# A change to a kernel

A Trainium2 kernel in raw Bass. Each change is traced through the code before it is run; then its result is given, and at the end why.

## The inputs

From the reference program:

~~~python
kernel_name = 'mk_flamingo_gated_d1_seqx_r4_c8a348'
~~~

The reference program's inputs, by name, type and shape:

~~~text
x: float32 [4, 512, 256]
ctx_1024: float32 [4, 512, 256]
g_xattn: float32 [1]
g_ffn: float32 [1]
L0_xattn_wq: float32 [1024, 256]
L0_xattn_wk: float32 [1024, 256]
L0_xattn_wv: float32 [1024, 256]
L0_xattn_wo: float32 [256, 1024]
L0_ffn_shared_up: float32 [2, 128, 256]
L0_ffn_shared_down: float32 [2, 256, 128]
L0_ffn_routed_up: float32 [16, 128, 256]
L0_ffn_routed_down: float32 [16, 256, 128]
L0_ffn_router_w: float32 [16, 256]
~~~

## The kernel

This version passes the check below. Parts that the changes do not touch are left out, as marked.

~~~python
from contextlib import ExitStack
import numpy as np
from concourse import mybir
F32 = mybir.dt.float32
F32R = mybir.dt.float32r
ALU = mybir.AluOpType
ACT = mybir.ActivationFunctionType
AX_X = mybir.AxisListType.X
P = 128
B, L, D = 4, 512, 256
H, DH, W = 16, 64, 64
QUAD = 32
ROPE_BASE = 10000.0
KC = D // P
TT = L // P
G = 4
GD = G * DH
GROUPS = H // G
UNITS = B * GROUPS
CHUNKS = UNITS * G
NS, NR, TOPK = 2, 16, 4
NE = NS + NR
SENT = 8 - TOPK
EPS = 1e-5
SCALE = float(DH) ** -0.5
MASKED = -1e30
PIECE = KC * D
WPIECES = 4 * GROUPS
RAW = 4
WARM_UP = 3
BUFS = 4
ORDER = [("k", 0), ("v", 0), ("q", 0), ("k", 1), ("q", 1), ("v", 1), ("q", 2), ("k", 2), ("v", 2), ("y", 0),
         ("q", 3), ("k", 3), ("v", 3), ("y", 1), ("y", 2), ("y", 3)]
PIECE_OF = {name: i for i, name in enumerate(ORDER)}
LO_ON_V = (0, 1, 2, 4, 6, 7, 8, 10, 12, 14, 16, 18, 20)
OPENED = 5
CLOSING = 61
WEIGHT_STEPS = {5: 9, 6: 10, 7: 11, 8: 12, 9: 13, 11: 14, 13: 15, 41: 16, 45: 17, 49: 18, 51: 19, 53: 20, 55: 21}
PRELOADED = 4
def products(stationary, moving):
    (sh, sl), (mh, ml) = stationary, moving
    return ((sh, mh), (sh, ml), (sl, mh))
def build(nc, x_d, ctx_d, gx_d, gf_d, w_d, e_d, rw_d, cos_d, sin_d, mask_d, ident_d, out_d):
    with ExitStack() as ctx:
        def sb(name, shape, dt=F32):
            return ctx.enter_context(nc.sbuf_tensor(name, shape, dt))
        def sem(name):
            return ctx.enter_context(nc.semaphore(name))
# ... lines 49 to 52 left out
        xTh = [sb(f"xTh{i}", [P, KC, L], F32R) for i in range(2)]
        xTl = [sb(f"xTl{i}", [P, KC, L], F32R) for i in range(2)]
        craw = sb("craw", [P, KC, L])
        cos = sb("cos", [P, L])
        sin = sb("sin", [P, L])
# ... lines 58 to 82 left out
        gate_bc = arena[:, 0:NR * L].rearrange("p (e n) -> p e n", e=NR)
# ... lines 84 to 86 left out
        pT = sb("pT", [P, 4, TT, P])
# ... lines 88 to 92 left out
        act_g = sneg_a[:, :, :, :].rearrange("p a t c -> p a (t c)")
        act_f = prob[:, :, :, :].rearrange("p a t c -> p a (t c)")
# ... lines 95 to 104 left out
        gT = craw[0:QUAD, 0, :]
        logits = craw[:, 1, 0:TT * QUAD].rearrange("p (t e) -> p t e", t=TT)
        gate = craw[:, 1, TT * QUAD:2 * TT * QUAD].rearrange("p (t e) -> p t e", t=TT)
        gT_d = nc.dram_tensor("gate_scratch", (B, NR, L), F32).ap()
        ring = [ctx.enter_context(nc.psum_tensor(f"ring{i}", [P, 2, L], F32)) for i in range(2)]
        psS = [ctx.enter_context(nc.psum_tensor(f"psS{i}", [P, TT, P], F32)) for i in range(2)]
        psT = ctx.enter_context(nc.psum_tensor("psT", [P, TT, P], F32))
        psO = ctx.enter_context(nc.psum_tensor("psO", [P, L], F32))
        in_x = [sem(f"in_x{b}") for b in range(B)]
        in_x0 = [sem(f"in_x0_{half}") for half in range(2)]
        in_ctx = sem("in_ctx")
        in_ctx0 = [sem(f"in_ctx0_{kc}") for kc in range(KC)]
        in_raw = [sem(f"in_raw{i}") for i in range(RAW)]
        in_ident, in_rope = sem("in_ident"), sem("in_rope")
        in_const = sem("in_const")
        idle_set = sem("idle_set")
        pool_init = sem("pool_init")
# ... lines 122 to 125 left out
        c_hi, c_lo = sem("c_hi"), sem("c_lo")
# ... lines 127 to 129 left out
        ln_norm = sem("ln_norm")
        xT_pe, xT_hi, xT_lo = sem("xT_pe"), sem("xT_hi"), sem("xT_lo")
# ... lines 132 to 139 left out
        p_pe, p_out = sem("p_pe"), sem("p_out")
        oT_pe, oT_hi, oT_lo = sem("oT_pe"), sem("oT_hi"), sem("oT_lo")
        y_pe, y_out = sem("y_pe"), sem("y_out")
        dve_link, pool_link = sem("dve_link"), sem("pool_link")
        r_pe, r_sub, r_exp = sem("r_pe"), sem("r_sub"), sem("r_exp")
        gT_out, gT_dram = sem("gT_out"), sem("gT_dram")
        xn_turned, x1_turned = sem("xn_turned"), sem("x1_turned")
        gate_in = [sem(f"gate_in{i}") for i in range(NR)]
        up_pe, f_gelu, f_mul = sem("up_pe"), sem("f_gelu"), sem("f_mul")
        f_hi, f_lo, down_pe = sem("f_hi"), sem("f_lo"), sem("down_pe")
        z_out, out_done = sem("z_out"), sem("out_done")
        def slot(i):
            return i if i < NE else i - NE
        def expert_piece(e):
            return WPIECES + e
# ... lines 155 to 185 left out
        experts = [(b, e) for b in range(B) for e in range(NE)]
        N = len(experts)
        after = {n: [] for n in range(N + 2)}
        for e in range(NS + PRELOADED, NE):
            after[e - PRELOADED].append(("w", expert_piece(e)))
        for b in range(B - 1):
            for e, kind in ((3, "stat"), (4, "norm_a"), (4, "norm_b")):
                after[b * NE + e].append((kind, B + b + 1))
            for quarter in range(4):
                after[b * NE + 5 + quarter].append(("turn", 4 * (b + 1) + quarter))
            for e, kind in ((9, "xhi"), (10, "xlo"), (11, "r"), (12, "rexp"), (13, "pick_a"), (14, "pick_b"),
                            (15, "gT")):
                after[b * NE + e].append((kind, b + 1))
            after[b * NE + 15] += [("spread", 4 * (b + 1) + quarter) for quarter in range(4)]
        for b in range(B):
            for quarter, e in enumerate((9, 12, 16, 17)):
                after[b * NE + e].append(("back", 4 * b + quarter))
            after[b * NE + NE + 1].append(("z", b))
        in_ring = ("xT", "q", "k", "v", "y", "r")
# ... lines 205 to 210 left out
        def banks(job):
            if job in ring_at:
                r = ring[ring_at[job] % 2]
                return [r[:, 0, :], r[:, 1, :]]
            return [psT[:, :, :].rearrange("p t c -> p (t c)"),
                    psO[:, :]]
        def both_banks(job):
            return ring[ring_at[job] % 2]
        def rotated(kind, u, pair=1):
            if kind == "k":
                return 2 * u + pair + 1
            return pair + 1 if u == 0 else u + 2
        def joined(kind, u, pair=1):
            return 2 * u + pair + 1 if kind == "k" or u < 2 else u + 3
        def rotations(kind, u):
            if kind == "k" or u == 0:
                return [(rotated(kind, u, pair), slice(pair, pair + 1)) for pair in range(2)]
            return [(rotated(kind, u), slice(0, 2))]
        def released(job):
            kind, n = job
            return {"xT": (xT_lo, n + 1), "q": (qk_mul[0], rotated("q", n)), "k": (qk_mul[1], rotated("k", n)),
                    "v": (v_out, n + 1), "y": (y_out, n + 1),
                    "r": (r_sub, n + 1)}[kind]
        def fillings(u):
            return u // 2 + 1
        def side(j):
            return 0 if j < B else (j - B) % 2
        def wait_w_lo(eng, i):
            on_v = sum(n <= i for n in LO_ON_V)
            if i in LO_ON_V:
                eng.wait_ge(w_lo_v, on_v)
            else:
                eng.wait_ge(w_lo_p, i + 1 - on_v)
        def wait_slot_free(eng, i):
            if i >= NE:
                kind, g = ORDER[slot(i)]
                eng.wait_ge(y_pe if kind == "y" else v_pe, (B - 1) * GROUPS + g + 1)
        def gated_parts(n):
            if n < NS:
                return xTh[1][:, n, :], xTl[1][:, n, :]
            return oTh[:, n % 2, :], oTl[:, n % 2, :]
        def sums(b, kc):
            if b % 2:
                return ring[1][:, kc, :]
            return psS[kc][:, :, :].rearrange("p t c -> p (t c)")
        def z_of(b):
            return x[:, b, :, :].rearrange("p t d -> p (t d)").rearrange("p (k n) -> p k n", k=KC)
# ... lines 258 to 260 left out
        def _(sp):
            def load_piece(i):
                if i >= RAW:
                    sp.wait_ge(w_hi, i - RAW + 1)
                    wait_w_lo(sp, i - RAW)
                src = w_d[i] if i < WPIECES else e_d[i - WPIECES]
                sp.dma_start(raw[:, i % RAW, :], src).then_inc(in_raw[i % RAW], 16)
            def load_ctx(b):
                sp.wait_ge(c_lo, b + 1)
                sp.dma_start(craw[:, :, :], ctx_d[b]).then_inc(in_ctx, 16)
            def shift_values(u):
                sp.wait_ge(v_out, u + 1)
                sp.dma_start(v_sh[W:P, u % 2, :, :], v_al[0:W, u % 2, :, :]).then_inc(v_in[u % 2], 16)
                sp.dma_start(v_sh[0:W, u % 2, 1:TT, :],
                             v_al[W:P, u % 2, 0:TT - 1, :]).then_inc(v_in[u % 2], 16)
            def spread_gates(n):
                b, quarter = divmod(n, 4)
                if quarter == 0:
                    sp.wait_ge(gT_out, b + 1)
                    sp.dma_start(gT_d[b], gT[0:NR, :]).then_inc(gT_dram, 16)
                    sp.wait_ge(gT_dram, 16 * (b + 1))
                for r in range(quarter * NR // 4, (quarter + 1) * NR // 4):
                    if b:
                        sp.wait_ge(f_mul, (b - 1) * NR + r + 1)
                    elif r == 0:
                        sp.wait_ge(qk_rot[0], joined("q", UNITS - 1))
                        sp.wait_ge(qk_rot[1], joined("k", UNITS - 1))
                    elif r == 4:
                        sp.wait_ge(s_pe, CHUNKS)
                        sp.wait_ge(s_exp, CHUNKS)
                    sp.dma_start(gate_bc[:, r, :],
                                 gT_d[b, r].partition_broadcast(P)).then_inc(gate_in[r], 16)
            load_piece(0)
            for kc in range(KC):
                sp.dma_start(craw[:, kc, :], ctx_d[0][:, kc, :]).then_inc(in_ctx0[kc], 16)
            for half in range(2):
                part = slice(2 * half, 2 * half + 2)
                sp.dma_start(x[:, 0, part, :], x_d[0][:, part, :]).then_inc(in_x0[half], 16)
            load_piece(1)
            sp.dma_start(ident[:, :], ident_d).then_inc(in_ident, 16)
            load_piece(2)
            sp.dma_start(cos[:, :], cos_d).then_inc(in_rope, 16)
            sp.dma_start(sin[:, :], sin_d).then_inc(in_rope, 16)
            load_piece(3)
            for dst, src in ((mask[:, :, :], mask_d), (rw[:, :, :], rw_d),
                             (gates_in[:, 0:1], gx_d.partition_broadcast(P)),
                             (gates_in[:, 1:2], gf_d.partition_broadcast(P))):
                sp.dma_start(dst, src).then_inc(in_const, 16)
            def store(b):
                for i in range(4):
                    part = slice(i % 2 * (L // 2), (i % 2 + 1) * (L // 2))
                    sp.wait_ge(z_out, 4 * b + i + 1)
                    sp.dma_start(out_d[b][:, i // 2, part], z_of(b)[:, i // 2, part]).then_inc(out_done, 16)
            def do(job):
                kind, n = job
                if kind == "w" and n + RAW < WPIECES + NE:
                    load_piece(n + RAW)
                elif kind == "q" and n % GROUPS == 0 and n // GROUPS + 1 < B:
                    b = n // GROUPS + 1
                    sp.dma_start(x[:, b, :, :], x_d[b]).then_inc(in_x[b], 16)
                    load_ctx(b)
                elif kind == "v":
                    shift_values(n)
                elif kind == "spread":
                    spread_gates(n)
                elif kind == "z":
                    store(n)
# ... lines 328 to 340 left out
        def _(pool):
            links = [0]
            def link(ins):
                links[0] += 1
                ins.then_inc(pool_link, 1)
                pool.wait_ge(pool_link, links[0])
# ... lines 347 to 352 left out
            def rotate_q(n):
                part = swap[:, 0, :, :]
                pool.wait_ge(qk_swap[0], rotated("q", n))
                link(pool.tensor_tensor(part, part, sin[:, :].unsqueeze(1).to_broadcast(part.shape),
                                        ALU.mult))
                pool.wait_ge(qk_mul[0], rotated("q", n))
                pool.tensor_tensor(qT[:, n % 2, :, :], qT[:, n % 2, :, :], part,
                                   ALU.add).then_inc(qk_rot[0], 1)
            def rotate_pair(i, n, pair):
                part = swap[:, i, pair, :]
                dst = (qT, kT)[i][:, n % 2, pair, W * i:W * i + L]
                pool.wait_ge(qk_swap[i], rotated("qk"[i], n, pair))
                link(pool.tensor_tensor(part, part, sin[:, :], ALU.mult))
                pool.wait_ge(qk_mul[i], rotated("qk"[i], n, pair))
                pool.tensor_tensor(dst, dst, part, ALU.add).then_inc(qk_rot[i], 1)
            def divide(c):
                pool.wait_ge(s_inv, c + 1)
                pool.tensor_tensor(prob[:, c % BUFS, :, :], prob[:, c % BUFS, :, :],
                                   rinv[:, c % BUFS, :].unsqueeze(2).to_broadcast([P, TT, P]),
                                   ALU.mult).then_inc(s_norm, 1)
            def do(job):
                kind, n = job
                if kind == "w" and n not in LO_ON_V:
                    pool.wait_ge(w_hi, n + 1)
                    pool.tensor_tensor(wl[:, slot(n), :], raw[:, n % RAW, :],
                                       wh[:, slot(n), :].bitcast(F32),
                                       ALU.subtract).then_inc(w_lo_p, 1)
                elif kind == "ctx":
                    pool.wait_ge(c_hi, n + 2)
                    pool.tensor_tensor(xTl[1][:, :, :], craw[:, :, :], xTh[1][:, :, :].bitcast(F32),
                                       ALU.subtract).then_inc(c_lo, 1)
                elif kind == "stat":
                    pool.wait_ge(ln_stat, n + 1)
                    if n:
                        pool.wait_ge(ln_norm, n)
                    power = pool.tensor_tensor(rstd[:, :], vare[:, :], mhalf[:, :], ALU.pow)
                    if n == 0:
                        power.then_inc(ln_rstd, 1)
                        return
                    link(power)
                    pool.tensor_tensor(shift[:, :], nmean[:, :], rstd[:, :], ALU.mult).then_inc(ln_rstd, 1)
            do(("stat", 0))
            pool.wait_ge(ln_norm, 1)
            do(("w", 3))
            pool.wait_ge(in_rope, 32)
            rotate_pair(1, 0, 0)
            rotate_pair(1, 0, 1)
            rotate_pair(0, 0, 0)
            rotate_pair(0, 0, 1)
# ... lines 402 to 427 left out
        def _(act):
            def round_bank_pair(dst, job, ready, done):
                act.wait_ge(ready, job[1] + 1)
                two = banks(job)
                if job in ring_at:
                    act.activation(dst[:, :, :], both_banks(job)[:, :, :], ACT.Copy).then_inc(done, 1)
                else:
                    act.activation(dst[:, 0, :], two[0], ACT.Copy)
                    act.activation(dst[:, 1, :], two[1], ACT.Copy).then_inc(done, 1)
            def gelu(n):
                act.wait_ge(up_pe, n + 1)
                if n >= 2:
                    act.wait_ge(f_lo, n - 1)
                act.activation(act_g[:, n % 2, :], ring[0][:, n % 2, :],
                               ACT.Gelu).then_inc(f_gelu, 1)
            def round_gated(n):
                b, e = experts[n]
                if e < NS:
                    act.wait_ge(f_gelu, n + 1)
                else:
                    act.wait_ge(f_mul, b * NR + e - NS + 1)
                if n < NS:
                    act.wait_ge(v_pe, UNITS)
                elif n < NS + 2:
                    act.wait_ge(y_pe, UNITS)
                else:
                    act.wait_ge(down_pe, KC * (n - 1))
                src = act_g if e < NS else act_f
                act.activation(gated_parts(n)[0], src[:, n % 2, :], ACT.Copy).then_inc(f_hi, 1)
            def expert(n):
                if 1 <= n <= N:
                    round_gated(n - 1)
                if n < N:
                    gelu(n)
            def do(job):
                kind, n = job
                if kind == "w":
                    act.wait_ge(in_raw[n % RAW], 16 * (n // RAW + 1))
                    wait_slot_free(act, n)
                    act.activation(wh[:, slot(n), :], raw[:, n % RAW, :], ACT.Copy).then_inc(w_hi, 1)
                elif kind == "ctx" and n == 0:
                    for kc in range(KC):
                        act.wait_ge(in_ctx0[kc], 16)
                        act.activation(xTh[1][:, kc, :], craw[:, kc, :], ACT.Copy).then_inc(c_hi, 1)
                elif kind == "ctx":
                    act.wait_ge(in_ctx, 16 * n)
                    act.wait_ge(v_pe, GROUPS * n)
                    act.activation(xTh[1][:, :, :], craw[:, :, :], ACT.Copy).then_inc(c_hi, 1)
                elif kind == "xT":
                    round_bank_pair(xTh[side(n)], job, xT_pe, xT_hi)
                elif kind == "v":
                    act.wait_ge(v_pe, n + 1)
                    if n >= 2:
                        act.wait_ge(oT_pe, 2 * (n - 1))
                        act.wait_ge(v_in[n % 2], 32 * (fillings(n) - 1))
                    act.activation(v_al[:, n % 2, :, :].rearrange("p t d -> p (t d)"),
                                   both_banks(job)[:, :, :].rearrange("p a n -> p (a n)"),
                                   ACT.Copy).then_inc(v_out, 1)
                elif kind == "expert":
                    expert(n)
                elif kind == "rexp":
                    act.wait_ge(r_sub, n + 1)
                    act.activation(lexp[:, :, :], lex[:, :, :], ACT.Exp).then_inc(r_exp, 1)
                elif kind == "xhi":
                    X = side(B + n)
                    act.wait_ge(xn_turned, 4 * n)
                    if n == 1:
                        act.wait_ge(down_pe, KC * NS)
                    else:
                        act.wait_ge(up_pe, NE * (n - 1))
                        act.wait_ge(r_pe, n - 1)
                    act.activation(xTh[X][:, :, :], xnT, ACT.Copy).then_inc(xT_hi, 1)
                elif kind in ("norm_a", "norm_b"):
                    normalise(n, kind)
            def normalise(j, kind):
                act.wait_ge(ln_rstd, j + 1)
                act.wait_ge(xT_pe, min(j, B + 1))
                if j > B + 1:
                    act.wait_ge(xn_turned, 4 * (j - B - 1))
                for t in range(TT // 2) if kind == "norm_a" else range(TT // 2, TT):
                    last = act.activation(xn[:, t, :], x[:, j % B, t, :], ACT.Identity,
                                          bias=shift[:, t:t + 1], scale=rstd[:, t:t + 1])
                if kind == "norm_b":
                    last.then_inc(ln_norm, 1)
            def softmax_numerator(c):
                act.wait_ge(s_max, c + 1)
                if c >= BUFS:
                    act.wait_ge(p_pe, c - BUFS + 1)
                for t in range(TT):
                    last = act.activation(prob[:, c % BUFS, t, :], sneg[c % BUFS][:, t, :], ACT.Exp,
                                          bias=nmax[:, c % 4, t:t + 1], scale=-1.0,
                                          accum_out=rsum[:, c % 4, t:t + 1])
                last.then_inc(s_exp, 1)
            def copy_transposed(c):
                act.wait_ge(p_pe, c + 1)
                if c >= 4:
                    act.wait_ge(oT_pe, c // 2 - 1)
                act.activation(pT[:, c % 4, :, :], psT[:, :, :], ACT.Copy).then_inc(p_out, 1)
            def round_att(p):
                act.wait_ge(oT_pe, p + 1)
                if p >= 2:
                    act.wait_ge(y_pe, p // 2)
                act.activation(oTh[:, p % 2, :], psO[:, :], ACT.Copy).then_inc(oT_hi, 1)
            for job in (("w", 0), ("ctx", 0), ("w", 1), ("w", 2), ("w", 3), ("xT", 0), ("w", 4), ("w", 5),
                        ("v", 0), ("w", 6)):
                do(job)
            act.wait_ge(in_const, consts)
            act.activation(tg[:, :], gates_in[:, :], ACT.Tanh).then_inc(tg_done, 1)
            act.activation(rw_parts[:, :, 0, :], rw[:, :, :], ACT.Copy).then_inc(rw_hi, 1)
            softmax_numerator(0)
            softmax_numerator(1)
# ... lines 539 to 584 left out
        def _(dve):
            links = [0]
            def link(ins):
                links[0] += 1
                ins.then_inc(dve_link, 1)
                dve.wait_ge(dve_link, links[0])
            def rest_bank_pair(dst, hi, job, hi_done, done):
                dve.wait_ge(hi_done, job[1] + 1)
                two = banks(job)
                if job in ring_at:
                    dve.tensor_tensor(dst[:, :, :], both_banks(job)[:, :, :], hi[:, :, :].bitcast(F32),
                                      ALU.subtract).then_inc(done, 1)
                else:
                    dve.tensor_tensor(dst[:, 0, :], two[0], hi[:, 0, :].bitcast(F32), ALU.subtract)
                    dve.tensor_tensor(dst[:, 1, :], two[1], hi[:, 1, :].bitcast(F32),
                                      ALU.subtract).then_inc(done, 1)
            def statistics(j):
                b = j % B
                if 1 <= j < B:
                    dve.wait_ge(in_x[b], 16)
                elif j:
                    dve.wait_ge(y_out, GROUPS * (b + 1))
                for t in range(TT):
                    if j == 0 and t % 2 == 0:
                        dve.wait_ge(in_x0[t // 2], 16)
                    last = dve.bn_stats(stats[:, t, :], x[:, b, t, :])
                link(last)
                for t in range(TT):
                    last = dve.bn_aggr(mv[:, t, :], stats[:, t, :])
                link(last)
                if j:
                    dve.tensor_scalar(nmean[:, :], mv[:, :, 0], -1.0, None, ALU.mult)
                dve.tensor_scalar(vare[:, :], mv[:, :, 1], EPS, None, ALU.add).then_inc(ln_stat, 1)
            def normalise_first():
                dve.wait_ge(ln_rstd, 1)
                for t in range(TT):
                    last = dve.tensor_scalar(xn[:, t, :], x[:, 0, t, :], mv[:, t, 0:1],
                                             rstd[:, t:t + 1], ALU.subtract, ALU.mult)
                last.then_inc(ln_norm, 1)
            def rotate(job, pair=None):
                kind, u = job
                i = "qk".index(kind)
                if u == 0:
                    dve.wait_ge(in_rope, 32)
                else:
                    dve.wait_ge(qk_rot[i], joined(kind, u - 1))
                if u >= 2:
                    dve.wait_ge(s_pe, G * (u - 1))
                dst = qT[:, u % 2, :, :] if kind == "q" else kT[:, u % 2, :, W:]
                for done, pairs in rotations(kind, u):
                    if pair is not None and pair != pairs.start:
                        continue
                    part = both_banks(job)[:, pairs, :]
                    dve.wait_ge(qk_pe[i], rotated("q", u, pairs.start) if u == 0 else u + 2)
                    dve.stream_shuffle(swap[:, i, pairs, :], part,
                                       [(lane + QUAD // 2) % QUAD for lane in range(QUAD)]
                                       ).then_inc(qk_swap[i], 1)
                    dve.tensor_tensor(dst[:, pairs, :], part,
                                      cos[:, :].unsqueeze(1).to_broadcast(part.shape),
                                      ALU.mult).then_inc(qk_mul[i], 1)
            def turn(dst, src, a):
                blocks = src[QUAD * a:QUAD * (a + 1), :, :].rearrange("p t (k c j) -> p t k c j", k=KC, c=4)
                for c in range(4):
                    to = dst[QUAD * c:QUAD * (c + 1), :, :].rearrange("p k (t a j) -> p t k a j", t=TT, a=4)
                    last = dve.transpose(to[:, :, :, a, :], blocks[:, :, :, c, :])
                return last
            def router(b):
                dve.wait_ge(r_pe, b + 1)
                if b == 0:
                    dve.wait_ge(c_lo, KC + B - 1)
                    dve.memset(gate[:, :, :], 0.0)
                by_tokens = banks(("r", b))[0][0:QUAD, :].rearrange("p (t a j) -> p t a j", t=TT, a=4)
                for a in range(4):
                    last = dve.transpose(logits[QUAD * a:QUAD * (a + 1), :, :], by_tokens[:, :, a, :])
                link(last)
                link(dve.tensor_tensor(lex[:, :, :], logits[:, :, 0:NR], logits[:, :, NR:], ALU.add))
                link(dve.tensor_reduce(lmax[:, :], lex[:, :, :], AX_X, ALU.max))
                dve.tensor_tensor(lex[:, :, :], lex[:, :, :],
                                  lmax[:, :].unsqueeze(2).to_broadcast([P, TT, NR]),
                                  ALU.subtract).then_inc(r_sub, 1)
            def pick_a(b):
                dve.wait_ge(r_exp, b + 1)
                link(dve.tensor_reduce(lsum[:, :], lexp[:, :, :], AX_X, ALU.add))
                link(dve.reciprocal(linv[:, :], lsum[:, :]))
                if b == 0:
                    dve.wait_ge(pool_init, 1)
                link(dve.tensor_tensor(pr[:, :, 0:NR], lexp[:, :, :],
                                       linv[:, :].unsqueeze(2).to_broadcast([P, TT, NR]), ALU.mult))
                for t in range(TT):
                    last = dve.max(top[:, t, :], pr[:, t, 0:NR])
                link(last)
            def pick_b(b):
                link(dve.memset(top[:, :, TOPK:8], -1.0))
                for t in range(TT):
                    last = dve.match_replace(rep[:, t, :], top[:, t, :], pr[:, t, :], -2.0)
                link(last)
                link(dve.scalar_tensor_tensor(gate[:, :, 0:NR], rep[:, :, 0:NR], -1.5, pr[:, :, 0:NR],
                                              ALU.is_lt, ALU.mult))
            def gated(n):
                b, e = experts[n]
                r = e - NS
                dve.wait_ge(f_gelu, n + 1)
                dve.wait_ge(gate_in[r], 16 * (b + 1))
                if b == 0 and r == 0:
                    dve.wait_ge(p_pe, CHUNKS)
                dve.wait_ge(f_hi, n - 1)
                dve.tensor_tensor(act_f[:, n % 2, :], act_g[:, n % 2, :], gate_bc[:, r, :],
                                  ALU.mult).then_inc(f_mul, 1)
            def rest_gated(n):
                b, e = experts[n]
                dve.wait_ge(f_hi, n + 1)
                hi, lo = gated_parts(n)
                src = act_g if e < NS else act_f
                dve.tensor_tensor(lo, src[:, n % 2, :], hi.bitcast(F32),
                                  ALU.subtract).then_inc(f_lo, 1)
            def expert(n):
                if 1 <= n <= N:
                    rest_gated(n - 1)
                if n < N and experts[n][1] >= NS:
                    gated(n)
            def do(job):
# ... lines 706 to 708 left out
                    dve.tensor_tensor(wl[:, slot(n), :], raw[:, n % RAW, :],
                                      wh[:, slot(n), :].bitcast(F32), ALU.subtract
                                      ).then_inc(w_lo_v, 1)
                elif kind == "ctx" and n == 0:
                    for kc in range(KC):
                        dve.wait_ge(c_hi, kc + 1)
                        dve.tensor_tensor(xTl[1][:, kc, :], craw[:, kc, :], xTh[1][:, kc, :].bitcast(F32),
                                          ALU.subtract).then_inc(c_lo, 1)
                elif kind == "stat":
                    statistics(n)
                elif (kind, n) == ("norm", 0):
                    normalise_first()
                elif kind == "xT":
                    rest_bank_pair(xTl[side(n)], xTh[side(n)], job, xT_hi, xT_lo)
                elif kind in "qk":
# ... lines 724 to 748 left out
                elif kind == "turn":
                    b, a = divmod(n, 4)
                    dve.wait_ge(ln_norm, B + b + 1)
                    if b == 1:
                        dve.wait_ge(oT_pe, CHUNKS // 2)
                    turn(xnT, xn, a).then_inc(xn_turned, 1)
                elif kind == "xlo":
                    X = side(B + n)
                    dve.wait_ge(xT_hi, B + n + 1)
                    dve.tensor_tensor(xTl[X][:, :, :], xnT, xTh[X][:, :, :].bitcast(F32),
                                      ALU.subtract).then_inc(xT_lo, 1)
                elif kind == "back":
                    b, a = divmod(n, 4)
                    dve.wait_ge(y_out, GROUPS * (b + 1))
                    if b == 0:
                        dve.wait_ge(oT_pe, CHUNKS // 2)
                    turn(x1T, x[:, b, :, :], a).then_inc(x1_turned, 1)
                elif kind == "expert":
                    expert(n)
                elif kind == "z":
                    dve.wait_ge(x1_turned, 4 * (n + 1))
                    for i in range(4):
                        kc, part = i // 2, slice(i % 2 * (L // 2), (i % 2 + 1) * (L // 2))
                        dve.wait_ge(down_pe, KC * (NE * (n + 1) - 1) + kc + 1)
                        dve.scalar_tensor_tensor(z_of(n)[:, kc, part], sums(n, kc)[:, part],
                                                 tg[:, 1:2], x1T[:, kc, part],
                                                 ALU.mult, ALU.add).then_inc(z_out, 1)
            def score_max(c):
                dve.wait_ge(s_pe, c + 1)
                if c == 0:
                    dve.wait_ge(in_const, consts)
                if c >= BUFS:
                    dve.wait_ge(s_exp, c - BUFS + 1)
                for t in range(TT):
                    last = dve.tensor_tensor_reduce(sneg[c % BUFS][:, t, :], psS[c % 2][:, t, :],
                                                    mask[:, min(t, 1), :], -SCALE, -MASKED * 1e3,
                                                    ALU.add, ALU.min, nmax[:, c % 4, t:t + 1])
                last.then_inc(s_max, 1)
            def invert(c):
                dve.wait_ge(s_exp, c + 1)
                if c >= BUFS:
                    dve.wait_ge(s_norm, c - BUFS + 1)
                dve.reciprocal(rinv[:, c % BUFS, :], rsum[:, c % BUFS, :]).then_inc(s_inv, 1)
            def rest_att(p):
                dve.wait_ge(oT_hi, p + 1)
                dve.tensor_tensor(oTl[:, p % 2, :], psO[:, :], oTh[:, p % 2, :].bitcast(F32),
                                  ALU.subtract).then_inc(oT_lo, 1)
            for job in (("w", 0), ("ctx", 0), ("stat", 0), ("w", 1), ("w", 2), ("norm", 0)):
                do(job)
            rotate(("k", 0), 0)
            do(("xT", 0))
            rotate(("k", 0), 1)
            do(("w", 4))
            rotate(("q", 0))
            rotate(("k", 1), 0)
# ... lines 804 to 820 left out
            for c, jobs in steps:
                if c == G + 3:
                    dve.wait_ge(rw_hi, 1)
                    dve.tensor_tensor(rw_parts[:, :, 1, :], rw[:, :, :],
                                      rw_parts[:, :, 0, :].bitcast(F32), ALU.subtract).then_inc(rw_lo, 1)
                if c % 2 == 0:
                    score_max(c)
                    score_max(c + 1)
                invert(c - 1)
                if c in attended:
                    rest_att(attended[c])
                for job in jobs:
                    do(job)
            invert(60)
            router(0)
            score_max(62)
            invert(61)
            rest_att(29)
            score_max(63)
            pick_a(0)
# ... lines 841 to 861 left out
        def _(pe):
            def product(out, stationary, moving, start=True, stop=True, check=False):
                n = len(stationary)
                for i, (s, m) in enumerate(zip(stationary, moving)):
                    for j, (a, b) in enumerate(products(s, m)):
                        last = pe.matmul(out, a, b, start=start and i == 0 and j == 0,
                                         stop=stop and i == n - 1 and j == 2,
                                         skip_group_check=check)
                return last
            def weights(i):
                pe.wait_ge(w_hi, i + 1)
                wait_w_lo(pe, i)
            def cols(i, a, n):
                return wh[:, slot(i), a:a + n], wl[:, slot(i), a:a + n]
            def keep_warm(count):
                bank = psS[0][:, :, :].rearrange("p t c -> p (t c)")
                for _ in range(count):
                    pe.matmul(bank, idle[:, 0:P], idle[:, :],
                              start=True, stop=True)
            def claim(job):
                if job == last_y:
                    pe.wait_ge(*released(ring_jobs[-1]))
                elif job in ring_at:
                    at = ring_jobs.index(job)
                    if at >= 2:
                        pe.wait_ge(*released(ring_jobs[at - 2]))
                elif job[0] == "r":
                    pe.wait_ge(p_out, CHUNKS)
                    pe.wait_ge(r_sub, job[1])
            def up(n):
                b, e = experts[n]
                i = expert_piece(e)
                if b == 0:
                    weights(i)
                if n < 2:
                    pe.wait_ge(*released(("r", 0)))
                else:
                    pe.wait_ge(f_gelu, n - 1)
                if e == 0:
                    pe.wait_ge(xT_lo, B + b + 1)
                X = side(B + b)
                product(ring[0][:, n % 2, :], [cols(i, kc * P, P) for kc in range(KC)],
                        [(xTh[X][:, kc, :], xTl[X][:, kc, :]) for kc in range(KC)]
                        ).then_inc(up_pe, 1)
            def down(n):
                b, e = experts[n]
# ... lines 908 to 919 left out
            def expert(n):
                if n < N - 1:
                    up(n)
                if n == N - 2:
                    up(n + 1)
                if n >= 4:
                    down(n - 2)
            def do(job):
# ... lines 928 to 941 left out
                elif kind in "qk":
# ... lines 943 to 949 left out
                    X = 0 if kind == "q" else 1
# ... lines 951 to 980 left out
                elif kind == "r":
                    pe.wait_ge(rw_lo, 1)
                    pe.wait_ge(xT_lo, B + n + 1)
                    X = side(B + n)
# ... lines 985 to 990 left out
            def scores(c):
                u, h = divmod(c, G)
                pe.wait_ge(qk_rot[0], joined("q", u, h // 2))
                pe.wait_ge(qk_rot[1], joined("k", u, h // 2))
                if c:
                    pe.wait_ge(s_max, c)
                for blk in range(L // W):
                    t, e = divmod(blk, 2)
                    for odd in range(2):
                        rows = slice(odd * DH, odd * DH + DH)
                        last = pe.matmul(psS[odd][e * W:(e + 1) * W, t, :],
                                         qT[rows, u % 2, h // 2, blk * W:(blk + 1) * W],
                                         kT[rows, u % 2, h // 2, blk * W:(blk + 2) * W],
                                         start=True, stop=True)
                        if blk == L // W - 1:
                            last.then_inc(s_pe, 1)
            def transpose_probs(c):
                pe.wait_ge(s_norm, c + 1)
                if c:
                    pe.wait_ge(p_out, c)
                for t in range(TT):
                    last = pe.transpose(psT[:, t, :], prob[:, c % BUFS, t, :], ident[:, :])
                last.then_inc(p_pe, 1)
            def values(p):
                u, pair = divmod(p, 2)
                pe.wait_ge(p_out, 2 * p + 2)
                if pair == 0:
                    pe.wait_ge(v_out, u + 1)
                    pe.wait_ge(v_in[u % 2], 32 * fillings(u))
                if p:
                    pe.wait_ge(oT_lo, p)
                else:
                    pe.wait_ge(pool_init, 1)
                for blk in range(L // W):
                    t, e = divmod(blk, 2)
                    v = v_al if e else v_sh
                    for h in range(2):
                        head = 2 * pair + h
                        last = pe.matmul(psO[h * DH:(h + 1) * DH, blk * W:(blk + 1) * W],
                                         v[:, u % 2, t, head * DH:(head + 1) * DH],
                                         pT[:, (2 * p + h) % 4, t, e * W:(e + 1) * W],
                                         start=True, stop=True)
                last.then_inc(oT_pe, 1)
            pe.wait_ge(idle_set, 1)
            keep_warm(WARM_UP)
            do(("k", 0))
            do(("v", 0))
            do(("xT", 0))
            keep_warm(1)
            do(("q", 0))
            do(("k", 1))
            scores(0)
# ... lines 1043 to 1084 left out
_OUT = ((B, L, D), "float32")
# ... lines 1086 to 1090 left out
    cos = np.ascontiguousarray(np.cos(ang).astype(np.float32))
    sin = np.sin(ang).astype(np.float32) * np.where(row % QUAD < QUAD // 2, -1, 1).astype(np.float32)[:, None]
# ... lines 1093 to 1097 left out
    return cos, np.ascontiguousarray(sin), mask, np.eye(P, dtype=np.float32)
def kernel(x, ctx_1024, g_xattn, g_ffn, L0_xattn_wq, L0_xattn_wk, L0_xattn_wv, L0_xattn_wo,
# ... lines 1100 to 1103 left out
    def a(v):
        return np.asarray(v)
# ... lines 1106 to 1119 left out
    cos, sin, mask, ident = tables()
# ... lines 1121 to 1124 left out
    args = [nc.dram_tensor(k, v.shape, F32, kind="ExternalInput").ap() for k, v in arrays.items()]
    args.append(nc.dram_tensor("out", (B, P, KC, L), F32, kind="ExternalOutput").ap())
# ... lines 1127 to 1130 left out
~~~

## The check

Each version is built for the chip and then run in the instruction-level simulator with its race detector on. The run must end, and the outputs must be finite and agree with the reference within bounds. A version can fail by a data race, a semaphore race, a deadlock, NaN or inf, wrong values, a read of memory that it has not written, or a refusal by the build. The simulator fills memory that was never written with NaN and refuses most reads of bytes that still belong to an earlier tile.

## Change 1, to the kernel above

~~~diff
--- before.py
+++ after.py
@@ -27,12 +27,12 @@
 PIECE = KC * D
 WPIECES = 4 * GROUPS
 RAW = 4
-WARM_UP = 3
+WARM_UP = 5
 BUFS = 4
 ORDER = [("k", 0), ("v", 0), ("q", 0), ("k", 1), ("q", 1), ("v", 1), ("q", 2), ("k", 2), ("v", 2), ("y", 0),
          ("q", 3), ("k", 3), ("v", 3), ("y", 1), ("y", 2), ("y", 3)]
 PIECE_OF = {name: i for i, name in enumerate(ORDER)}
-LO_ON_V = (0, 1, 2, 4, 6, 7, 8, 10, 12, 14, 16, 18, 20)
+LO_ON_V = (0, 2, 4, 6, 7, 8, 10, 12, 14, 16, 18, 20)
 OPENED = 5
 CLOSING = 61
 WEIGHT_STEPS = {5: 9, 6: 10, 7: 11, 8: 12, 9: 13, 11: 14, 13: 15, 41: 16, 45: 17, 49: 18, 51: 19, 53: 20, 55: 21}
@@ -115,7 +115,7 @@
         in_ctx = sem("in_ctx")
         in_ctx0 = [sem(f"in_ctx0_{kc}") for kc in range(KC)]
         in_raw = [sem(f"in_raw{i}") for i in range(RAW)]
-        in_ident, in_rope = sem("in_ident"), sem("in_rope")
+        in_ident, in_cos, in_sin = sem("in_ident"), sem("in_cos"), sem("in_sin")
         in_const = sem("in_const")
         idle_set = sem("idle_set")
         pool_init = sem("pool_init")
@@ -191,14 +191,18 @@
         for b in range(B - 1):
             for e, kind in ((3, "stat"), (4, "norm_a"), (4, "norm_b")):
                 after[b * NE + e].append((kind, B + b + 1))
-            for quarter in range(4):
-                after[b * NE + 5 + quarter].append(("turn", 4 * (b + 1) + quarter))
-            for e, kind in ((9, "xhi"), (10, "xlo"), (11, "r"), (12, "rexp"), (13, "pick_a"), (14, "pick_b"),
-                            (15, "gT")):
+            if b == 0:
+                after[7].append(("xT", B + 1))
+            else:
+                for quarter in range(4):
+                    after[b * NE + 5 + quarter].append(("turn", 4 * (b + 1) + quarter))
+                after[b * NE + 9].append(("xhi", b + 1))
+                after[b * NE + 10].append(("xlo", b + 1))
+            for e, kind in ((11, "r"), (12, "rexp"), (13, "pick_a"), (14, "pick_b"), (15, "gT")):
                 after[b * NE + e].append((kind, b + 1))
             after[b * NE + 15] += [("spread", 4 * (b + 1) + quarter) for quarter in range(4)]
-        for b in range(B):
-            for quarter, e in enumerate((9, 12, 16, 17)):
+        for b, slots in enumerate(((9, 11, 16, 17), (2, 11, 16, 17), (2, 11, 16, 17), (3, 5, 7, 9))):
+            for quarter, e in enumerate(slots):
                 after[b * NE + e].append(("back", 4 * b + quarter))
             after[b * NE + NE + 1].append(("z", b))
         in_ring = ("xT", "q", "k", "v", "y", "r")
@@ -290,17 +294,17 @@
                         sp.wait_ge(s_exp, CHUNKS)
                     sp.dma_start(gate_bc[:, r, :],
                                  gT_d[b, r].partition_broadcast(P)).then_inc(gate_in[r], 16)
+            for half in range(2):
+                part = slice(2 * half, 2 * half + 2)
+                sp.dma_start(x[:, 0, part, :], x_d[0][:, part, :]).then_inc(in_x0[half], 16)
             load_piece(0)
             for kc in range(KC):
                 sp.dma_start(craw[:, kc, :], ctx_d[0][:, kc, :]).then_inc(in_ctx0[kc], 16)
-            for half in range(2):
-                part = slice(2 * half, 2 * half + 2)
-                sp.dma_start(x[:, 0, part, :], x_d[0][:, part, :]).then_inc(in_x0[half], 16)
             load_piece(1)
+            sp.dma_start(cos[:, :], cos_d).then_inc(in_cos, 16)
             sp.dma_start(ident[:, :], ident_d).then_inc(in_ident, 16)
+            sp.dma_start(sin[:, :], sin_d).then_inc(in_sin, 16)
             load_piece(2)
-            sp.dma_start(cos[:, :], cos_d).then_inc(in_rope, 16)
-            sp.dma_start(sin[:, :], sin_d).then_inc(in_rope, 16)
             load_piece(3)
             for dst, src in ((mask[:, :, :], mask_d), (rw[:, :, :], rw_d),
                              (gates_in[:, 0:1], gx_d.partition_broadcast(P)),
@@ -392,10 +396,10 @@
                     link(power)
                     pool.tensor_tensor(shift[:, :], nmean[:, :], rstd[:, :], ALU.mult).then_inc(ln_rstd, 1)
             do(("stat", 0))
-            pool.wait_ge(ln_norm, 1)
+            do(("w", 1))
+            pool.wait_ge(in_sin, 16)
+            rotate_pair(1, 0, 0)
             do(("w", 3))
-            pool.wait_ge(in_rope, 32)
-            rotate_pair(1, 0, 0)
             rotate_pair(1, 0, 1)
             rotate_pair(0, 0, 0)
             rotate_pair(0, 0, 1)
@@ -436,8 +440,11 @@
                     act.activation(dst[:, 1, :], two[1], ACT.Copy).then_inc(done, 1)
             def gelu(n):
                 act.wait_ge(up_pe, n + 1)
-                if n >= 2:
+                if n >= 2 and experts[n - 2][1] < NS:
                     act.wait_ge(f_lo, n - 1)
+                elif n >= 2:
+                    b, e = experts[n - 2]
+                    act.wait_ge(f_mul, b * NR + e - NS + 1)
                 act.activation(act_g[:, n % 2, :], ring[0][:, n % 2, :],
                                ACT.Gelu).then_inc(f_gelu, 1)
             def round_gated(n):
@@ -452,8 +459,8 @@
                     act.wait_ge(y_pe, UNITS)
                 else:
                     act.wait_ge(down_pe, KC * (n - 1))
-                src = act_g if e < NS else act_f
-                act.activation(gated_parts(n)[0], src[:, n % 2, :], ACT.Copy).then_inc(f_hi, 1)
+                src = act_g[:, n % 2, :] if e < NS else act_f[:, n % 4, :]
+                act.activation(gated_parts(n)[0], src, ACT.Copy).then_inc(f_hi, 1)
             def expert(n):
                 if 1 <= n <= N:
                     round_gated(n - 1)
@@ -490,20 +497,17 @@
                     act.activation(lexp[:, :, :], lex[:, :, :], ACT.Exp).then_inc(r_exp, 1)
                 elif kind == "xhi":
                     X = side(B + n)
-                    act.wait_ge(xn_turned, 4 * n)
-                    if n == 1:
-                        act.wait_ge(down_pe, KC * NS)
-                    else:
-                        act.wait_ge(up_pe, NE * (n - 1))
-                        act.wait_ge(r_pe, n - 1)
+                    act.wait_ge(xn_turned, 4 * (n - 1))
+                    act.wait_ge(up_pe, NE * (n - 1))
+                    act.wait_ge(r_pe, n - 1)
                     act.activation(xTh[X][:, :, :], xnT, ACT.Copy).then_inc(xT_hi, 1)
                 elif kind in ("norm_a", "norm_b"):
                     normalise(n, kind)
             def normalise(j, kind):
                 act.wait_ge(ln_rstd, j + 1)
-                act.wait_ge(xT_pe, min(j, B + 1))
-                if j > B + 1:
-                    act.wait_ge(xn_turned, 4 * (j - B - 1))
+                act.wait_ge(xT_pe, min(j, B + 2))
+                if j > B + 2:
+                    act.wait_ge(xn_turned, 4 * (j - B - 2))
                 for t in range(TT // 2) if kind == "norm_a" else range(TT // 2, TT):
                     last = act.activation(xn[:, t, :], x[:, j % B, t, :], ACT.Identity,
                                           bias=shift[:, t:t + 1], scale=rstd[:, t:t + 1])
@@ -528,7 +532,7 @@
                 if p >= 2:
                     act.wait_ge(y_pe, p // 2)
                 act.activation(oTh[:, p % 2, :], psO[:, :], ACT.Copy).then_inc(oT_hi, 1)
-            for job in (("w", 0), ("ctx", 0), ("w", 1), ("w", 2), ("w", 3), ("xT", 0), ("w", 4), ("w", 5),
+            for job in (("w", 0), ("ctx", 0), ("w", 1), ("xT", 0), ("w", 2), ("w", 3), ("w", 4), ("w", 5),
                         ("v", 0), ("w", 6)):
                 do(job)
             act.wait_ge(in_const, consts)
@@ -615,17 +619,22 @@
                 if j:
                     dve.tensor_scalar(nmean[:, :], mv[:, :, 0], -1.0, None, ALU.mult)
                 dve.tensor_scalar(vare[:, :], mv[:, :, 1], EPS, None, ALU.add).then_inc(ln_stat, 1)
-            def normalise_first():
+            def normalise_first(half):
                 dve.wait_ge(ln_rstd, 1)
-                for t in range(TT):
+                for t in range(2 * half, 2 * half + 2):
                     last = dve.tensor_scalar(xn[:, t, :], x[:, 0, t, :], mv[:, t, 0:1],
                                              rstd[:, t:t + 1], ALU.subtract, ALU.mult)
-                last.then_inc(ln_norm, 1)
+                if half:
+                    last.then_inc(ln_norm, 1)
+            def rest_ctx(kc):
+                dve.wait_ge(c_hi, kc + 1)
+                dve.tensor_tensor(xTl[1][:, kc, :], craw[:, kc, :], xTh[1][:, kc, :].bitcast(F32),
+                                  ALU.subtract).then_inc(c_lo, 1)
             def rotate(job, pair=None):
                 kind, u = job
                 i = "qk".index(kind)
                 if u == 0:
-                    dve.wait_ge(in_rope, 32)
+                    dve.wait_ge(in_cos, 16)
                 else:
                     dve.wait_ge(qk_rot[i], joined(kind, u - 1))
                 if u >= 2:
@@ -687,15 +696,14 @@
                 dve.wait_ge(gate_in[r], 16 * (b + 1))
                 if b == 0 and r == 0:
                     dve.wait_ge(p_pe, CHUNKS)
-                dve.wait_ge(f_hi, n - 1)
-                dve.tensor_tensor(act_f[:, n % 2, :], act_g[:, n % 2, :], gate_bc[:, r, :],
+                dve.tensor_tensor(act_f[:, n % 4, :], act_g[:, n % 2, :], gate_bc[:, r, :],
                                   ALU.mult).then_inc(f_mul, 1)
             def rest_gated(n):
                 b, e = experts[n]
                 dve.wait_ge(f_hi, n + 1)
                 hi, lo = gated_parts(n)
-                src = act_g if e < NS else act_f
-                dve.tensor_tensor(lo, src[:, n % 2, :], hi.bitcast(F32),
+                src = act_g[:, n % 2, :] if e < NS else act_f[:, n % 4, :]
+                dve.tensor_tensor(lo, src, hi.bitcast(F32),
                                   ALU.subtract).then_inc(f_lo, 1)
             def expert(n):
                 if 1 <= n <= N:
@@ -709,15 +717,8 @@
                     dve.tensor_tensor(wl[:, slot(n), :], raw[:, n % RAW, :],
                                       wh[:, slot(n), :].bitcast(F32), ALU.subtract
                                       ).then_inc(w_lo_v, 1)
-                elif kind == "ctx" and n == 0:
-                    for kc in range(KC):
-                        dve.wait_ge(c_hi, kc + 1)
-                        dve.tensor_tensor(xTl[1][:, kc, :], craw[:, kc, :], xTh[1][:, kc, :].bitcast(F32),
-                                          ALU.subtract).then_inc(c_lo, 1)
                 elif kind == "stat":
                     statistics(n)
-                elif (kind, n) == ("norm", 0):
-                    normalise_first()
                 elif kind == "xT":
                     rest_bank_pair(xTl[side(n)], xTh[side(n)], job, xT_hi, xT_lo)
                 elif kind in "qk":
@@ -749,8 +750,6 @@
                 elif kind == "turn":
                     b, a = divmod(n, 4)
                     dve.wait_ge(ln_norm, B + b + 1)
-                    if b == 1:
-                        dve.wait_ge(oT_pe, CHUNKS // 2)
                     turn(xnT, xn, a).then_inc(xn_turned, 1)
                 elif kind == "xlo":
                     X = side(B + n)
@@ -762,6 +761,8 @@
                     dve.wait_ge(y_out, GROUPS * (b + 1))
                     if b == 0:
                         dve.wait_ge(oT_pe, CHUNKS // 2)
+                    else:
+                        dve.wait_ge(z_out, 4 * b)
                     turn(x1T, x[:, b, :, :], a).then_inc(x1_turned, 1)
                 elif kind == "expert":
                     expert(n)
@@ -793,11 +794,16 @@
                 dve.wait_ge(oT_hi, p + 1)
                 dve.tensor_tensor(oTl[:, p % 2, :], psO[:, :], oTh[:, p % 2, :].bitcast(F32),
                                   ALU.subtract).then_inc(oT_lo, 1)
-            for job in (("w", 0), ("ctx", 0), ("stat", 0), ("w", 1), ("w", 2), ("norm", 0)):
-                do(job)
+            do(("stat", 0))
+            do(("w", 0))
+            rest_ctx(0)
+            normalise_first(0)
+            rest_ctx(1)
+            normalise_first(1)
             rotate(("k", 0), 0)
+            rotate(("k", 0), 1)
             do(("xT", 0))
-            rotate(("k", 0), 1)
+            do(("w", 2))
             do(("w", 4))
             rotate(("q", 0))
             rotate(("k", 1), 0)
@@ -826,15 +832,18 @@
                 if c % 2 == 0:
                     score_max(c)
                     score_max(c + 1)
-                invert(c - 1)
+                if c < CLOSING - 1:
+                    invert(c - 1)
                 if c in attended:
                     rest_att(attended[c])
                 for job in jobs:
+                    if (c, job[0]) == (CLOSING - 2, "xT"):
+                        invert(CLOSING - 2)
                     do(job)
             invert(60)
             router(0)
+            invert(61)
             score_max(62)
-            invert(61)
             rest_att(29)
             score_max(63)
             pick_a(0)
@@ -885,8 +894,11 @@
                     at = ring_jobs.index(job)
                     if at >= 2:
                         pe.wait_ge(*released(ring_jobs[at - 2]))
+                elif job[0] == "xT" and job[1]:
+                    pe.wait_ge(p_out, CHUNKS)
+                    pe.wait_ge(oT_lo, CHUNKS // 2)
                 elif job[0] == "r":
-                    pe.wait_ge(p_out, CHUNKS)
+                    pe.wait_ge(xT_lo, B + 2)
                     pe.wait_ge(r_sub, job[1])
             def up(n):
                 b, e = experts[n]
@@ -1034,9 +1046,8 @@
             pe.wait_ge(idle_set, 1)
             keep_warm(WARM_UP)
             do(("k", 0))
+            do(("xT", 0))
             do(("v", 0))
-            do(("xT", 0))
-            keep_warm(1)
             do(("q", 0))
             do(("k", 1))
             scores(0)
~~~

### Trace

1. Hunks in order.
- `WARM_UP` 3→5; piece 1 leaves `LO_ON_V`: `w_lo_v`, `w_lo_p`, `wl`.
- `in_rope` split into `in_cos`, `in_sin`.
- `after`: for b=0 a PE job ("xT", 5) at step 7 replaces turn/xhi/xlo of batch 1; "back" slots move.
- SP: load order.
- Pool: `ln_norm` wait dropped, ("w",1) added, `in_sin`.
- `gelu`: waits `f_mul` for routed experts; `round_gated`, `gated`, `rest_gated` use `act_f[:, n % 4]`; the `f_hi` wait leaves `gated`.
- `xhi`, `normalise`: counts of `xn_turned`, `xT_pe`.
- ACT opening order.
- DVE: `normalise_first(half)`, `rest_ctx`, `in_cos`; "turn" loses `oT_pe`; "back" gains `z_out`; opening order; `invert` moves.
- PE `claim`: psT/psO for xT and r; opening order k, xT, v.

2. Piece counts. Of the first ten pieces, Pool now handles 1, 3, 5, 9. For i=1: `on_v`=1 (only 0), so `w_lo_p` ≥ 1. For i=3: `on_v`=2, `w_lo_p` ≥ 2. For i=2: `w_lo_v` ≥ 2, and DVE order is w0, w2, w4. Pool order w1, w3 matches, so counts agree.

3. DMA semaphores. `in_cos` and `in_sin` each take one DMA and are waited at 16. DVE reads only `cos`, Pool only `sin`. The Trainium skill, DMA: Bandwidth & Descriptors, asks for one semaphore per in-flight transfer, and that holds here.

4. Can the opening form a cycle? ACT: w0, ctx0, w1, xT0, w2, w3. ACT xT0 needs `xT_pe` 1. PE runs k0 then xT0, which needs `ln_norm` 1: DVE stat0, Pool rstd, DVE `normalise_first(1)`. k0 needs w0 and `c_lo` 2, both earlier on DVE. Pool `rotate_pair(1,0,0)` needs DVE `rotate(k0,0)`, which needs k0 and `in_cos`. DVE xT0 needs ACT xT0, DVE w2 needs ACT w2 just after it. Pool w3 needs `w_hi` 4. SP `load_piece(4)` needs only w0. PE v0 needs piece 1. No printed wait points backwards. Ring placement (`ring_jobs`, lines 205–210) is left out; if xT0 is off the ring, `job[1]`=0 skips the new `claim` branch.

5. `normalise_first` split. Halves write `xn[:,0:2]` and `xn[:,2:4]`; only the last instruction increments `ln_norm`, the pattern of the old four-instruction loop. `rest_ctx` between them touches `xTl[1]`, disjoint from `xn`. `mv` is covered by `link(last)` in `statistics`. The dropped Pool `ln_norm` wait: Pool stat n≥1 still has `pool.wait_ge(ln_norm, n)` before overwriting `rstd`, which closes it.

6. `act_f` shape. `prob` is indexed `c % BUFS`, so its second axis is 4 and `n % 4` stays in bounds. Last softmax readers are covered by `p_pe` ≥ CHUNKS at b=0, r=0 (n=2, slot 2); later slots follow on DVE behind that wait.

7. Does `gated(n)` overwrite `act_f[n%4]` while n−4 is still read? Readers: ACT `round_gated(n-4)` and DVE `rest_gated(n-4)`. DVE `expert(n)` runs `rest_gated(n-1)` first, with `f_hi` ≥ n, covering the ACT read. For the DVE read: `gated(n)` waits `f_gelu` ≥ n+1. ACT ran `round_gated(n-1)` before `gelu(n)` with `down_pe` ≥ KC·(n−2), i.e. down(n−3) finished. Down reads the low part; its waits are left out. If it waits `f_lo` ≥ n−2, `rest_gated(n-4)` is chained. For n=6: `round_gated(5)` waits `down_pe` 8, down(3). No printed line opens a race.

8. `gelu(n)` overwrites `act_g[n%2]`. Routed n−2: its only reader of `act_g` is `gated(n-2)`. n=4: experts[2]=(0,2), `f_mul` ≥ 1. n=20: experts[18]=(1,0), shared, `f_lo` ≥ 19. n=71: (3,15), 48+13+1=62, the count of `gated(69)`. ACT already waited on that value in `round_gated(n-2)`. Covered.

9. `rest_gated(n)` writes `oTl[n%2]`, read by down(n−2): `f_hi` ≥ n+1 follows `down_pe` ≥ KC·(n−1) on ACT. This previously also held; closed by that chain.

10. New job ("xT", 5). side(5)=1; banks psT and psO. PE claims with `p_out` ≥ 64 and `oT_lo` ≥ 32: the last readers of psT and psO in attention. But r0 also uses `banks(("r",b))[0]`; `released(("r",0))` in `up` suggests r0 is a ring job, so not psT. ACT `round_bank_pair` waits `xT_pe` ≥ 6 and writes `xTh[1]`, which `gated_parts(0)` and `(1)` use, read by down(0), down(1). The old guard `down_pe` ≥ KC·NS is gone. Is the write ordered? At step 7 ACT has run `round_gated(6)` or at least `round_gated(5)`, waiting `down_pe` ≥ 8 ≥ 4. DVE `xTl[1]` follows `xT_hi` 6. Closed. ACT and DVE reads of the banks are serialised by `xT_hi`.

11. Counts. `xT_pe`: jobs 0..5 give 6. `xT_hi`: 6 after xT5; xhi(2) gives 7, and `xlo` waits B+2+1=7. `xT_lo` 6 for up(18) and r1; 7 for batch 2. `xn_turned`: batch 2 gives 4, xhi(2) waits 4; xhi(3) waits 8. `normalise(5)` waits `xT_pe` 5; j=6 waits 6 (xT5 read `xn`); j=7 waits `xn_turned` 4. All agree.

12. r jobs on psT. r1 waits `xT_lo` ≥ 6 (DVE finished psT and psO) and `r_sub` ≥ 1. r2 waits `r_sub` 2. `p_out` is implied through xT5. Can step 7 stall? PE xT5 needs `ln_norm` 6 from ACT step 4; ACT xT5 waits PE at step 7, PE up(8) comes later. No cycle.

13. "turn" without `oT_pe`. First turn is now batch 2 at step 23. The buffer behind `xnT` is left out; it probably aliases an attention buffer. DVE itself waited `oT_pe` 32 at back(0), step 9. Turn for batch 3 overwrites `xnT` read by xhi(2), xlo(2): DVE waited `xT_hi` 7, and `ln_norm` 8 chains through ACT and PE up(36). Ordered.

14. "back" moves. z(b) stands at b·18+19: 19, 37, 55, 73. First back of b=1 is at 20, b=2 at 38, b=3 at 57, each after z(b−1) on DVE. `z_out` ≥ 4b is incremented by earlier DVE instructions, so no self-deadlock, and it orders the read of `x1T` before the overwrite. `x[:, b]` is read by stat/norm (B+b), for b ≥ 1 in the previous batch, and after that overwritten only by z(b), after `x1_turned`. If `x1T` and `xnT` shared bytes, old backs at 9 before xlo at 10 would have failed.

15. `invert` moves. The range of `steps` is left out. With `invert(60)` after the loop and `score_max(62)` after it, the loop ends at c=60 (covering `score_max` 60, 61). Old: c=60 ran invert(59). New: `c < 60` skips it, and invert(59) runs at c=59 before the "xT" job, after invert(58). The count holds only if step 59 holds an xT job; that table is unseen, and xT4 near the close fits. invert(59) needs `s_exp` 60, from `score_max(59)` at c=58, and ACT may place xT4 relative to softmax(59) either way without needing later DVE work on the printed lines. invert(61) before `score_max(62)`: needs `s_exp` 62, `s_norm` 58, both from earlier work; softmax(61) waits `p_pe` 58. A cycle arises if ACT puts a `round_att` that waits on `rest_att(29)` before softmax(61): `round_att` waits `oT_pe`, and values(30) needs `oT_lo` 30 from `rest_att(29)`. `round_att(30)` before softmax(61) would need `p_out` 62, impossible, so this closes.

16. Weighing. No printed line yields a certain fault. Residual risks: a missing xT job at step 59 or unseen ACT order (deadlock), and the same-engine overwrite of `act_f`, which step 7 traced through down's unseen waits (race). The riskiest new access is ACT's write of `xTh[1]` from psT/psO in ("xT", 5), closed by `act.wait_ge(down_pe, KC * (n - 1))` and the new `claim` waits. The forecast is a pass.

Verdict before the run: it passes the check (chance of passing: 62 in 100).

### Result

The version passed the check. It also gave the right result on a Trainium2 chip.

## Why change 1 passed

A near version failed with a data race:

~~~text
RaceCondition: Single-core race (core 0)
WRITE(pT) without proper synchronization with prior op READ(pT) which is DVE instruction #909, but this WRITE is only synchronized with DVE instructions through #908.
Prior Instruction I-3400 : DVE TensorScalarPtr wait:S[down_pe]>=35 out=[dt.float32@x_set:[[4096, 128], [1, 256]]] in=[dt.float32@psS0_set:[[512, 128], [1, 256]], dt.float32@tg_set+1:[[2, 128], [1, 1]], dt.float32@pT_set+1024:[[2048, 128], [1, 256]]] op0=AluOpType.mult reverse0=False op1=AluOpType.add reverse1=False apply_transpose=False is_tensor_scalar_addr=False is_scalar_tensor_tensor=True is_tensor_tensor_scan=False negate_second_output=False  update:S[z_out]++1
[cut]
~~~

From that version to this one:

~~~diff
--- before.py
+++ after.py
@@ -762,4 +762,6 @@
                     if b == 0:
                         dve.wait_ge(oT_pe, CHUNKS // 2)
+                    else:
+                        dve.wait_ge(z_out, 4 * b)
                     turn(x1T, x[:, b, :, :], a).then_inc(x1_turned, 1)
                 elif kind == "expert":
~~~

The most exposed place is `x1T`, which the message shows as bytes of `pT`. The "z" job reads it in `dve.scalar_tensor_tensor(z_of(n)[:, kc, part], sums(n, kc)[:, part], tg[:, 1:2], x1T[:, kc, part], ...)`, and the next batch's `turn(x1T, x[:, b, :, :], a)` overwrites it on the same engine. The deciding rule comes from the message: that write must be synchronized with the earlier DVE read, and queue order did not count.

The prior instruction waits `down_pe` ≥ 35 = 2·17 + 0 + 1, so it belongs to z(0), kc=0. The writer is cut off; it is likely back(4). The change moves it from step 27 to step 20, one step after z(0) at 19. In the kernel before the change, eight expert steps lay between them, and their waits (`f_hi` through ACT, `down_pe`, likely `f_lo`) likely carried the order.

The added `dve.wait_ge(z_out, 4 * b)` closes it. All four z instructions increment `z_out`, so 4, 8 and 12 mean every read of batch b−1 is complete. The Trainium skill, VectorE: DVE Perf Modes, reports stale same-engine reads after writes; for a write after a read it does not say. The near version on a chip: not run.

The trace in hindsight. Step 14 decided it: first backs at 20, 38, 57 after z at 19, 37, 55, ordered by `z_out` ≥ 4b. Step 16 ranked the `xTh[1]` write as riskiest instead, while the near version failed on `x1T`.



Steps 4, 7, 10, 13 and 15 rested on left-out lines or guesses (`ring_jobs`, down's waits, r0 in the ring, the buffer behind `xnT`, an xT job at step 59). The pass settles two doubts: invert(59) runs without deadlock, and the `act_f[:, n % 4, :]` reuse raised no race. The message shows that `x1T` lies in `pT`.

To carry over. When a schedule change moves a buffer's overwrite close behind its last read on the same engine, check that a wait covering those reads, such as one on a semaphore they increment, or an explicit drain stands before the write; the distant waits that ordered them earlier may no longer lie in between.
